# A change to a kernel

A Trainium2 kernel in raw Bass. Each change is traced through the code before it is run; then its result is given, and at the end why.

## The inputs

The reference program's inputs, by name, type and shape:

~~~text
x: float32 [4, 256, 256]
itok_BxS_13_99985: int32 [4, 256]
ctx_2048: float32 [4, 256, 256]
L0_attn_Wq: float32 [256, 256]
L0_attn_Wk: float32 [256, 256]
L0_attn_Wv: float32 [256, 256]
L0_attn_Wb: float32 [256, 16]
L0_attn_bb: float32 [16]
L0_attn_Wo: float32 [256, 256]
L0_ffn_router_weight: float32 [16, 256]
L0_ffn_router_bias: float32 [16]
L0_ffn_gate_up_proj: float32 [16, 256, 512]
L0_ffn_gate_up_proj_bias: float32 [16, 512]
L0_ffn_down_proj: float32 [16, 256, 256]
L0_ffn_down_proj_bias: float32 [16, 256]
L1_attn_wqkv: float32 [768, 256]
L1_attn_wg: float32 [256, 256]
L1_attn_wo: float32 [256, 256]
L1_attn_gn_weight: float32 [4]
L1_attn_gn_bias: float32 [4]
L1_xattn_w: float32 [256]
L1_xattn_u: float32 [256]
L1_ffn_sim_matrix: float32 [256, 32]
L1_ffn_gates: float32 [32]
L1_ffn_w_q: float32 [32, 64, 256]
L1_ffn_w_k: float32 [32, 64, 256]
L1_ffn_w_v: float32 [32, 64, 256]
L1_ffn_o_weights: float32 [32, 64, 256]
~~~

## The kernel

This version passes the check below. Parts that the changes do not touch are left out, as marked.

~~~python
from contextlib import ExitStack
import numpy as np
import concourse.bass as bass
from concourse import mybir
from concourse.alu_op_type import AluOpType as ALU
ACT = mybir.ActivationFunctionType
F32 = mybir.dt.float32
BF16 = mybir.dt.bfloat16
F32R = mybir.dt.float32r
I32 = mybir.dt.int32
AX = mybir.AxisListType.X
P = 128
# ... lines 13 to 15 left out
H, D = 16, 16
NP = H // 2
# ... lines 18 to 24 left out
class Link:
    def __init__(self, eng, sem, per, it):
        self.eng, self.sem, self.per, self.it, self.n = eng, sem, per, it, 0
    def __call__(self, ins, behind=0):
        self.n += 1
        ins.then_inc(self.sem, 1)
        self.eng.wait_ge(self.sem, self.it * self.per + self.n - behind)
    def wait(self):
        self.eng.wait_ge(self.sem, self.it * self.per + self.n)
    def close(self):
        assert self.n == self.per, ("links", self.n, self.per)
def apart(eng, passed):
    eng.sem_inc(passed, 1)
def deferred(eng, stage, norm):
    stage(0, False)
    with eng.Fori(1, NB) as b:
        stage(b, True)
# ... lines 42 to 80 left out
def build(nc, io, consts, out, debug=None):
    with ExitStack() as ctx:
# ... lines 83 to 95 left out
        def layer(run, stage):
            run(nc, io, consts, bank, g, out)
            if debug != stage or stage == "all":
                return True
            with nc.semaphore("finish") as finish, nc.Block() as block:
                @block.sync
                def _(sp):
                    sp.dma_start(out.rearrange("b (t p) c -> p b t c", p=P), g["xn"][:]).then_inc(finish, 16)
                    sp.wait_ge(finish, 16)
# ... lines 105 to 107 left out
        with ExitStack() as early:
# ... lines 109 to 111 left out
            with ExitStack() as later:
# ... lines 113 to 116 left out
                for run, stage in ((layer1_retention, "attn1"), (layer1_recurrence, "wkv"), (layer1_mixed_experts, "all")):
                    if not layer(run, stage):
# ... lines 119 to 123 left out
        return ctx.enter_context(nc.semaphore(f"{tag}_{name}"))
    def dram(name, shape, dt=F32):
        return nc.dram_tensor(f"{tag}_{name}", shape, dt, kind="Internal").ap()
    return sb, sem, dram
def layer0_attention(nc, io, consts, bank, g, out):
    with ExitStack() as ctx:
        layer0_attention_in(nc, io, consts, bank, g, *tools(nc, ctx, "l0a"))
def layer0_attention_in(nc, io, consts, bank, g, sb, sem, dram):
    ident, xn, xt, neg_half = (g[n] for n in ("ident", "xn", "xt", "neg_half"))
    identb, ready, passed = sb("identb", [P, P], BF16), g["ready"], g["passed"]
    rope = sb("rope", [P, TB, 2 * D])
    masks = sb("masks", [P, 4, 2 * P], BF16)
    eye32 = sb("eye32", [P, Q * Q])
    wqk = sb("wqk", [P, CC, 2 * C])
    wvb = sb("wvb", [P, CC, C + H])
    wo = sb("wo", [P, CC, C])
    bb = sb("bb", [P, H])
    x_in = sb("x_in", [P, TB, C])
    x_res = sb("x_res", [P, TB, C])
    xs_t = sb("xs_t", [P, CC, T])
    v_first = sb("v_first", [P, TB, H, D])
    v_next = sb("v_next", [P, TB, H, D])
    v = sb("v", [P, TB, H, D])
    beta = sb("beta", [P, TB, H])
    roped = sb("roped", [P, TB, 2 * C])
    ropet = sb("ropet", [P, TB, 2 * C])
    left = sb("left", [P, TB, 2 * H, 6, D], BF16)
    right = sb("right", [P, TB, H, 6, D], BF16)
    left_t = sb("left_t", [99, 2, H, T], BF16)
    right_t = sb("right_t", [99, H, T], BF16)
    rowmax = sb("rowmax", [P, TB, 2, H])
    negmax = sb("negmax", [P, 2, H])
    nmf = sb("nmf", [P, TB, 2, H])
    nmr = sb("nmr", [P, TB, 2, H])
    nm3 = sb("nm3", [P, TB, 2, 3, H], BF16)
    nm_t = sb("nm_t", [96, T], BF16)
    e_nat = sb("e_nat", [P, H, 3 * P])
    e_t = sb("e_t", [P, 2, H, 3 * P])
    den = sb("den", [P, 2, H])
    gain = sb("gain", [P, 2, H])
    gtmp = sb("gtmp", [P, 2, H])
    gain_next = sb("gain_next", [P, 2 * H])
    gain_rows = sb("gain_rows", [P, Q])
    diag = sb("diag", [P, 2 * H, Q])
    low = sb("low", [P, Q, Q])
    inv = sb("inv", [P, Q, Q])
    invt = sb("invt", [P, 2, 136])
    inv_t = sb("inv_t", [P, 2, H, Q])
    u1 = sb("u1", [P, TB, H, 2 * D])
    rhs = sb("rhs", [P, H, D])
    rden = sb("rden", [P, TB, H])
    maskf = e_nat[:].rearrange("p h c -> p (h c)")[:, 0:8 * P]
    o_t = g["ct"][:].rearrange("p b k t -> p (b k t)")[:, 0:4 * T].rearrange("p (a t) -> p a t", a=4)
    o_nat = g["ct"][:, 2].rearrange("p k t -> p (k t)").rearrange("p (t c) -> p t c", t=TB)
    on_t = g["ct"][:, 3]
    consts_in, x_loaded, x_res_in, moved = (sem(n) for n in ("consts_in", "x_loaded", "x_res_in", "moved"))
    xt_psum, xt_sbuf = sem("xt_psum"), sem("xt_sbuf")
    qkv_psum, v_sbuf, part_s = sem("qkv_psum"), sem("v_sbuf"), sem("part_s")
    beta_s, stack_s = sem("beta_s"), sem("stack_s")
    turned, turned_act, turned_dve = sem("turned"), sem("turned_act"), sem("turned_dve")
    scores, neg_s, e_nat_s, max_q = sem("scores"), sem("neg_s"), sem("e_nat_s"), sem("max_q")
    nm3_s, nmt_psum, nmt_sbuf, nm_rows = sem("nm3_s"), sem("nmt_psum"), sem("nmt_sbuf"), sem("nm_rows")
    e_t_s = sem("e_t_s")
    diag_s, inv_s = sem("diag_s"), sem("inv_s")
    res_psum, rhs_s, sol_psum, sol_s = sem("res_psum"), sem("rhs_s"), sem("sol_psum"), sem("sol_s")
    o_psum, o_sbuf, ot_psum, onat_s, on_psum, on_sbuf, wo_psum = (sem(n) for n in (
        "o_psum", "o_sbuf", "ot_psum", "onat_s", "on_psum", "on_sbuf", "wo_psum"))
    project_link, front_link, back_link, setup_s = (sem(n) for n in ("project_link", "front_link", "back_link", "setup_s"))
    TURNS = 3 * TB * 2
    TURN_BANKS = (5, 0, 1, 2)
    SLOT = (0, 2, 4)
    NG = 2
    HG = H // NG
    SOLVE_BANK = (6, 7)
    STEPS = TB * NQ
    DESCENT = (0, 4, 7, 10, 13, 16, 19, 22, 25, 28, Q - 1)
    PROJECT_LINKS, FRONT_LINKS, BACK_LINKS = 5, 143, 16
    norm = Norm(nc, g, sb, bank(6), 0)
    x_dram = io["x"].rearrange("b (t p) c -> b p t c", p=P)
    BESIDE_SOLVE = ((("turn", 2),), (("scores", 0),), (("scores", 1),), (("scores", 2),), (("scores", 3),), (("scores", 4),),
# ... lines 204 to 209 stand in the diff
            eng = stages.pop("eng")
            def go(name, *at):
                if name in stages:
                    stages[name](*at)
            def beside_solve(i, stage, third):
                for name, *at in stage:
                    if name != "project":
                        go(name, i, *at)
                    elif third:
                        go(name, i + 1, *at)
            def body(b, second=True, third=True):
                if second:
                    go("turn", b + 1, 0)
                    go("turn", b + 1, 1)
                for c in range(STEPS):
                    for half, name in ((0, "residual"), (1, "solution")):
                        go(name, b, c)
                        if second:
                            beside_solve(b + 1, BESIDE_SOLVE[2 * c + half], third)
                go("outputs", b, 0)
                if second:
                    after_scores(b + 1, third, lambda n: n in BESIDE_NUMERATORS and go("outputs", b, 1 + BESIDE_NUMERATORS.index(n)))
                else:
                    for n in range(1, 5):
# ... lines 234 to 253 stand in the diff
            body(NB - 1, second=False)
        @block.sync
        def _(sp):
            sp.dma_start(x_in[:], x_dram[0]).then_inc(x_loaded, 16)
            sp.dma_start(ident[:], consts["ident"]).then_inc(consts_in, 16)
            for n, name in enumerate(("L0_attn_Wq", "L0_attn_Wk")):
                sp.dma_start(wqk[:, :, n * C:(n + 1) * C], io[name].rearrange("(k p) n -> p k n", p=P)).then_inc(consts_in, 16)
            sp.dma_start(wvb[:, :, 0:C], io["L0_attn_Wv"].rearrange("(k p) n -> p k n", p=P)).then_inc(consts_in, 16)
            sp.dma_start(wvb[:, :, C:C + H], io["L0_attn_Wb"].rearrange("(k p) n -> p k n", p=P)).then_inc(consts_in, 16)
            sp.dma_start(rope[:], consts["rope"]).then_inc(consts_in, 16)
            sp.dma_start(maskf, consts["masks"]).then_inc(consts_in, 16)
            sp.dma_start(eye32[:], consts["eye32"]).then_inc(consts_in, 16)
            sp.dma_start(wo[:], io["L0_attn_Wo"].rearrange("(k p) n -> p k n", p=P)).then_inc(consts_in, 16)
            sp.dma_start(bb[:], io["L0_attn_bb"].rearrange("(a h) -> a h", a=1).broadcast_to([P, H])).then_inc(consts_in, 16)
            def residual(b, c):
                if c == 0:
                    sp.wait_ge(norm.turn_s, b + 1)
                    sp.dma_start(x_res[:], x_dram[b]).then_inc(x_res_in, 16)
            def weigh(i):
                if type(i) is not int or i < NB - 1:
                    sp.wait_ge(xt_psum, i + 1)
                    sp.dma_start(x_in[:], x_dram[i + 1]).then_inc(x_loaded, 16)
            def invert(i, third):
                sp.wait_ge(nmt_sbuf, i + 1)
                for k in range(2):
                    sp.dma_start(left_t[96:99, k, :, :], nm_t[48 * k:48 * k + 48, :]).then_inc(nm_rows, 16)
            run(eng=sp, residual=residual, weigh=weigh, invert=invert)
        @block.scalar
        def _(act):
            act.wait_ge(consts_in, 16 * 10)
            nc.scalar.copy(masks[:].rearrange("p a b -> p (a b)"), maskf).then_inc(setup_s, 1)
            nc.scalar.copy(identb[:], ident[:]).then_inc(setup_s, 1)
            act.sem_inc(norm.xt_s, 1)
            def project(i, n):
                if n == 0:
                    act.wait_ge(xt_psum, i + 1)
                    nc.scalar.copy(xs_t[:].rearrange("p a b -> p (a b)"), bank(0)).then_inc(xt_sbuf, 1)
                elif n == 2:
                    act.wait_ge(beta_s, i + 1)
                    if type(i) is not int or i:
                        act.wait_ge(moved, 2 * i - 1)
                    for t in range(TB):
                        cp = nc.scalar.copy(v_first[:, t].rearrange("p h d -> p (h d)"), bank(3 + t)[:, 0:C])
                    cp.then_inc(v_sbuf, 1)
                elif n == 3:
                    for k in range(2):
                        act.wait_ge(part_s, i * 3 + k + 1)
                        for s in SLOTS[k][1:]:
                            for t in range(TB):
                                cp = nc.scalar.copy(left[:, t, :, s, :], left[:, t, :, SLOTS[k][0], :])
                    cp.then_inc(stack_s, 1)
            def turn(i, n):
                for gr in (4 * n, 4 * n + 2):
                    act.wait_ge(turned, i * TURNS + gr + 1)
                    turn_out(nc.scalar.copy, gr, left_t, right_t, bank, TURN_BANKS).then_inc(turned_act, 1)
            def weigh(i):
                act.wait_ge(e_nat_s, i * NP + NP)
                for q in range(NQ):
                    src = e_nat[Q * q:Q * q + Q, :, P:3 * P].rearrange("r h (s c) -> r s h c", s=2)[:, :, :, Q * q:Q * q + Q]
                    cp = nc.scalar.copy(diag[Q * q:Q * q + Q].rearrange("r (s h) j -> r s h j", s=2), src)
                cp.then_inc(diag_s, 1)
            def scores_(i, n):
                if n < 4:
                    for p in (2 * n, 2 * n + 1):
                        act.wait_ge(neg_s, i * NP + p + 1)
                        for h in (2 * p, 2 * p + 1):
                            sc = bank(SLOT[p % 3] + h % 2)
                            for s, (lo, hi) in enumerate(((0, 2 * P), (2 * P, 3 * P))):
                                ex = nc.scalar.activation(e_nat[:, h, lo:hi], sc[:, lo:hi], ACT.Exp, scale=0.25,
                                                          bias=negmax[:, s, h:h + 1], accum_out=den[:, s, h:h + 1])
                        ex.then_inc(e_nat_s, 1)
            def solution(i, c):
                t, q = divmod(c, NQ)
                for gr in range(NG):
                    act.wait_ge(sol_psum, i * 16 + c * NG + gr + 1)
                    nc.scalar.copy(u1[Q * q:Q * q + Q, t, HG * gr:HG * gr + HG, 0:D],
                                   bank(SOLVE_BANK[gr])[Q * q:Q * q + Q, 0:HG * D].rearrange("p (h d) -> p h d", d=D)).then_inc(sol_s, 1)
            def invert(i, third):
                act.wait_ge(nmt_psum, i + 1)
                nc.scalar.copy(nm_t[:], bank(2).bitcast(BF16)[0:96, 0:T]).then_inc(nmt_sbuf, 1)
            def numerators(i, n):
                for m in (2 * n, 2 * n + 1):
                    k, p = divmod(m, NP)
                    act.wait_ge(scores, i * 4 * NP + 2 * NP + m + 1)
                    src = bank(SLOT[(m + 2 * NP) % 3], 2).rearrange("p (h c) -> p h c", h=2)[:, :, 0:3 * P]
                    nc.scalar.activation(e_t[:, k, 2 * p:2 * p + 2, :], src, ACT.Exp, scale=0.25).then_inc(e_t_s, 1)
            def outputs(b, n):
# ... lines 341 to 343 left out
                elif n == 2:
                    act.wait_ge(on_psum, b + 1)
                    nc.scalar.copy(on_t.rearrange("p a b -> p (a b)"), bank(6)).then_inc(on_sbuf, 1)
                elif n == 4:
                    norm.scalar(act, b)
            run(eng=act, project=project, turn=turn, scores=scores_, weigh=weigh, solution=solution, invert=invert,
                numerators=numerators, outputs=outputs)
        @block.vector
        def _(dve):
# ... lines 353 to 358 left out
            def project(i, n):
# ... lines 360 to 379 left out
                elif n == 3:
# ... lines 381 to 397 left out
            def scores_(i, n):
                if n >= 0:
                    for m in (2 * n, 2 * n + 1):
                        k, p = divmod(m, NP)
                        dve.wait_ge(scores, i * 4 * NP + m + 1)
# ... lines 403 to 415 left out
                    blink.it, blink.n = b, 0
                    return
                t, q = divmod(c, NQ)
                rows = slice(Q * q, Q * q + Q)
                for gr in range(NG):
                    hs = slice(HG * gr, HG * gr + HG)
                    dve.wait_ge(res_psum, b * 14 + (c - 1) * NG + gr + 1)
                    src = bank(SOLVE_BANK[gr])[rows, 0:HG * D].rearrange("p (h d) -> p h d", d=D)
                    gn = gain[rows, 1 - t, hs].rearrange("p (h a) -> p h a", a=1).broadcast_to([Q, HG, D])
                    blink(nc.vector.tensor_tensor(rhs[rows, hs, :], src, gn, ALU.mult))
                    nc.vector.tensor_tensor(rhs[rows, hs, :], rhs[rows, hs, :], v[rows, t, hs, :], ALU.add).then_inc(rhs_s, 1)
            def weigh(i):
                dve.wait_ge(e_nat_s, i * NP + NP)
                flink(nc.vector.tensor_scalar(gtmp[:], den[:], 0.0, None, ALU.is_equal))
                flink(nc.vector.tensor_tensor(gtmp[:], gtmp[:], den[:], ALU.add))
                flink(nc.vector.reciprocal(gtmp[:], gtmp[:]))
                flink(nc.vector.scalar_tensor_tensor(out=gain_next[:].rearrange("p (s h) -> p s h", s=2), in0=gtmp[:], scalar=-1.0,
                                                     in1=beta[:], op0=ALU.mult, op1=ALU.mult))
                flink(nc.vector.transpose(gain_rows[:], gain_next[:]))
            def invert(i, third):
                flink(nc.vector.tensor_copy(gain[:].rearrange("p s h -> p (s h)"), gain_next[:]))
                dve.wait_ge(max_q, i * NP + NP)
                for s in range(2):
                    ts = nc.vector.tensor_scalar(nmf[:, 1 - s], rowmax[:, s], FLOOR, -1.0, ALU.max, ALU.mult)
                flink(ts)
                flink(nc.vector.tensor_copy(nm3[:, :, :, 0, :], nmf[:]))
                flink(nc.vector.tensor_tensor(nmr[:], nmf[:], nm3[:, :, :, 0, :], ALU.subtract))
                flink(nc.vector.tensor_copy(nm3[:, :, :, 1, :], nmr[:]))
                nc.vector.tensor_tensor(nm3[:, :, :, 2, :], nmr[:], nm3[:, :, :, 1, :], ALU.subtract).then_inc(nm3_s, 1)
            def descend(i, n):
                if n == 0:
                    flink(nc.vector.tensor_copy(inv[:].rearrange("p k r -> p (k r)"), eye32[:]))
                    dve.wait_ge(diag_s, i + 1)
                    flink(nc.vector.transpose(low[:].rearrange("p r j -> p j r"), diag[:].rearrange("p g j -> p j g")))
                    flink(nc.vector.tensor_tensor(low[:], low[:], gain_rows[:].rearrange("p (r a) -> p r a", a=1).broadcast_to([P, Q, Q]),
                                                  ALU.mult))
                for j in range(DESCENT[n], DESCENT[n + 1]):
                    k, mid = j + 1, (j + 1 + Q) // 2
                    parts = [(lo, hi, tmp) for lo, hi, tmp in ((j + 1, mid, invt[:, 0]), (mid, Q, invt[:, 1])) if hi > lo]
                    if len(parts) == 1:
                        flink.wait()
                    for op in (0, 1):
                        for lo, hi, tmp in parts:
                            tmp = tmp[:, 0:k * (hi - lo)].rearrange("p (k r) -> p k r", k=k)
                            part = inv[:, 0:k, lo:hi]
                            if op:
                                ins = nc.vector.tensor_tensor(part, part, tmp, ALU.add)
                            else:
                                col = low[:, lo:hi, j:j + 1].rearrange("p r a -> p a r").broadcast_to([P, k, hi - lo])
                                ins = nc.vector.tensor_tensor(tmp, inv[:, 0:k, j:j + 1].broadcast_to([P, k, hi - lo]), col, ALU.mult)
                            flink(ins, behind=len(parts) - 1)
                flink.wait()
                if n == 9:
                    nc.vector.transpose(inv_t[:].rearrange("p s h r -> p r (s h)"), inv[:].rearrange("p k r -> p r k")).then_inc(inv_s, 1)
            def outputs(b, n):
                if n == 1:
                    dve.wait_ge(ot_psum, b + 1)
                    ot = bank(6, 2).rearrange("p (t h d) -> p t h d", t=TB, h=H)
                    blink(nc.vector.reciprocal(rden[:], ot[:, :, :, D]))
                    nc.vector.tensor_tensor(o_nat.rearrange("p t (h d) -> p t h d", d=D), ot[:, :, :, 0:D],
                                            rden[:].rearrange("p t (h a) -> p t h a", a=1).broadcast_to([P, TB, H, D]), ALU.mult).then_inc(onat_s, 1)
                elif n == 3:
                    dve.wait_ge(wo_psum, b + 1)
                    dve.wait_ge(x_res_in, b * 16 + 16)
                    blink(nc.vector.tensor_tensor(norm.y[:].rearrange("p t c -> p (t c)"), bank(7), x_res[:].rearrange("p t c -> p (t c)"), ALU.add))
                    norm.vector(dve, b)
            run(eng=dve, project=project, turn=turn, scores=scores_, weigh=weigh, residual=residual, invert=invert,
                descend=descend, outputs=outputs)
            plink.close()
            flink.close()
            blink.close()
        @block.gpsimd
        def _(pool):
            pool.wait_ge(ready, 1)
            def invert(i, third):
                if type(i) is not int or i:
                    pool.wait_ge(sol_s, i * 16)
                else:
                    carry(0)
                pool.wait_ge(moved, 2 * i + 1)
                apart(pool, passed)
                nc.gpsimd.tensor_copy(v[:], v_next[:]).then_inc(moved, 1)
                if third:
                    pool.wait_ge(moved, 2 * i + 2)
                    carry(i + 1)
            def carry(i):
                pool.wait_ge(v_sbuf, i + 1)
                apart(pool, passed)
                nc.gpsimd.tensor_copy(v_next[:], v_first[:]).then_inc(moved, 1)
            def project(i, n):
                if n == 3:
                    for k in range(3):
                        pool.wait_ge(part_s, i * 3 + k + 1)
                        apart(pool, passed)
                        src = left[:, :, H:2 * H, SLOTS[k][0], :]
                        for s in SLOTS_B[k]:
                            cp = nc.gpsimd.tensor_copy(right[:, :, :, s, :], src)
                    cp.then_inc(stack_s, 1)
# ... lines 514 to 520 stand in the diff
            pe.wait_ge(setup_s, 4)
            pe.wait_ge(ready, 1)
            pe.sem_inc(norm.turn_s, 1)
            def free_slot(i, n):
                if n < NP:
                    pe.wait_ge(e_nat_s, i * NP + n + 1)
                elif n < 2 * NP:
                    pe.wait_ge(max_q, i * NP + n - NP + 1)
                else:
# ... lines 530 to 536 stand in the diff
                        for t in range(TB):
                            mm = nc.tensor.transpose(bank(0)[:, c * T + t * P:c * T + t * P + P], x_in[:, t, c * P:c * P + P], ident[:])
                    mm.then_inc(xt_psum, 1)
                elif n in (1, 2):
                    pe.wait_ge(xt_sbuf, i + 1)
                    for t in (n - 1,):
                        for w, dst in ((wqk, bank(1 + t)), (wvb, bank(3 + t)[:, 0:C + H])):
                            for c in range(CC):
                                mm = nc.tensor.matmul(dst, xs_t[:, c, t * P:t * P + P], w[:, c, :], start=(c == 0), stop=(c == CC - 1))
                            mm.then_inc(qkv_psum, 1)
            def turn(i, n):
                if n >= 0:
                    if n == 0 and (type(i) is not int or i):
                        pe.wait_ge(e_t_s, i * 2 * NP)
                    pe.wait_ge(stack_s, i * 2 + 2)
                    for gr in range(4 * n, 4 * n + 4):
                        a, t, hh = gr // 4, gr // 2 % 2, gr % 2
                        if gr >= 4:
                            done, m = (turned_act, turned_dve)[gr % 2], (gr - 4) // 2 + 1
                            pe.wait_ge(done, i * (TURNS // 2) + m)
                        dst = bank(TURN_BANKS[gr % 4]).bitcast(BF16)
                        for j in range(8):
                            h = 8 * hh + j
                            src = right[:, t, h] if a == 2 else left[:, t, (H if a == 0 else 0) + h]
                            mm = nc.tensor.transpose(dst[0:96, j * P:j * P + P], src.rearrange("p s d -> p (s d)"), identb[:])
                        mm.then_inc(turned, 1)
            def scores_(i, n):
                if n >= 0:
                    if n == 0:
                        pe.wait_ge(turned_act, i * (TURNS // 2) + TURNS // 2)
                        pe.wait_ge(turned_dve, i * (TURNS // 2) + TURNS // 2)
                    for m in (2 * n, 2 * n + 1):
                        k, p = divmod(m, NP)
                        if m >= 3:
                            free_slot(i, m - 3)
                        for h in (2 * p, 2 * p + 1):
                            dst = bank(SLOT[m % 3] + h % 2)
                            nc.tensor.matmul(dst[:, P:3 * P], identb[:], masks[:, k, :], start=True, stop=False, skip_group_check=True)
                            nc.tensor.matmul(dst[:, 0:2 * P], left_t[0:96, k, h, P:T], right_t[0:96, h, :], start=False, stop=True,
                                             skip_group_check=True)
                            mm = nc.tensor.matmul(dst[:, 2 * P:3 * P], left_t[0:96, k, h, 0:P], right_t[0:96, h, 0:P], start=False,
                                                  stop=True, skip_group_check=True)
                        mm.then_inc(scores, 1)
            def invert(i, third):
                if third:
                    pe.wait_ge(v_sbuf, i + 2)
                    pe.wait_ge(part_s, i * 3 + 4)
                pe.wait_ge(nm3_s, i + 1)
                for t in range(TB):
                    mm = nc.tensor.transpose(bank(2).bitcast(BF16)[0:96, t * P:t * P + P], nm3[:, t].rearrange("p k a h -> p (k a h)"), identb[:])
                mm.then_inc(nmt_psum, 1)
            def numerators(i, n):
                if n == 0:
                    pe.wait_ge(nm_rows, i * 32 + 32)
                for m in (2 * n, 2 * n + 1):
                    k, p = divmod(m, NP)
                    free_slot(i, 2 * NP + m - 3)
                    for h in (2 * p, 2 * p + 1):
                        dst = bank(SLOT[(m + 2 * NP) % 3] + h % 2)
                        two = dst[:, 0:4 * P].rearrange("p (a c) -> p a c", a=2)[:, :, 0:P]
                        nc.tensor.matmul(two, identb[:], masks[:, 2 + k, :].rearrange("p (a c) -> p a c", a=2), start=True, stop=False,
                                         skip_group_check=True)
                        nc.tensor.matmul(dst[:, 0:2 * P], right_t[:, h, 0:P], left_t[:, k, h, :], start=False, stop=True, skip_group_check=True)
                        mm = nc.tensor.matmul(dst[:, 2 * P:3 * P], right_t[:, h, P:T], left_t[:, k, h, P:T], start=False, stop=True,
                                              skip_group_check=True)
                    mm.then_inc(scores, 1)
            def residual(b, c):
                if c == 0:
                    pe.wait_ge(inv_s, b + 1)
                    pe.wait_ge(e_t_s, b * 2 * NP + 2 * NP)
                    pe.wait_ge(moved, 2 * b + 2)
                    return
                t, q = divmod(c, NQ)
                rows = slice(Q * q, Q * q + Q)
                for gr in range(NG):
                    pe.wait_ge(sol_s, b * 16 + (c - 1) * NG + gr + 1)
                    apart(pe, passed)
                    for i in range(HG):
                        h = HG * gr + i
                        dst = bank(SOLVE_BANK[gr])[rows, i * D:i * D + D]
# ... lines 617 to 637 left out
            def outputs(b, n):
# ... lines 639 to 646 left out
                elif n == 1:
# ... lines 648 to 652 left out
                elif n == 2:
# ... lines 654 to 658 left out
                elif n == 3:
# ... lines 660 to 665 left out
                elif n == 4:
                    norm.tensor(pe, b)
            run(eng=pe, project=project, turn=turn, scores=scores_, residual=residual, solution=solution,
                invert=invert, numerators=numerators, outputs=outputs)
# ... lines 670 to 674 left out
class Norm:
    def __init__(self, nc, g, sb, out_bank, before, links_before=None):
# ... lines 677 to 681 left out
        self.before = NB * before
        self.links_before = NB * (before if links_before is None else links_before)
# ... lines 684 to 728 left out
def layer0_experts_by_token_in(nc, io, bank, g, sb, sem, dram):
# ... lines 730 to 742 left out
    with nc.Block() as block:
# ... lines 744 to 749 left out
        def _(act):
# ... lines 751 to 753 left out
            def stage(b, before):
# ... lines 755 to 759 left out
            deferred(act, stage, lambda b: norm.scalar(act, b))
        @block.vector
        def _(dve):
# ... lines 763 to 775 left out
            def stage(b, before):
# ... lines 777 to 800 left out
            deferred(dve, stage, lambda b: norm.vector(dve, b))
# ... lines 802 to 806 left out
        def _(pe):
# ... lines 808 to 815 left out
            def stage(b, before):
# ... lines 817 to 833 left out
            deferred(pe, stage, lambda b: norm.tensor(pe, b))
# ... lines 835 to 856 left out
def layer0_experts_by_router_in(nc, io, consts, bank, g, sb, sem, dram):
# ... lines 858 to 887 left out
    def each_expert(eng, expert):
        expert(0, 0, True, False)
        expert(1, 1, False, False)
        with eng.Fori(1, E // 2 - 1) as it:
# ... lines 892 to 901 left out
    with nc.Block() as block:
# ... lines 903 to 910 left out
        def _(act):
            nc.scalar.copy(x_high[:], xt[:]).then_inc(x_high_s, 1)
            def high_weights(x, e, part):
                if part == 0:
                    act.wait_ge(w_in[e], (x - e) * 16 + 32)
                    if type(x) is not int or x > 1:
# ... lines 917 to 928 left out
            def expert(x, e, first, last):
# ... lines 930 to 934 left out
                for n in range(UNITS):
# ... lines 936 to 939 left out
                    elif not first:
# ... lines 941 to 950 left out
        def _(dve):
# ... lines 952 to 989 left out
            def expert(x, e, first, last):
# ... lines 991 to 1018 left out
                def finish(x, e):
# ... lines 1020 to 1024 left out
                if type(x) is not int or x:
# ... lines 1026 to 1033 left out
                if not first:
                    finish(x - 1, 1 - e)
# ... lines 1036 to 1043 left out
                if last:
                    finish(x, e)
# ... lines 1046 to 1080 left out
        def _(pe):
# ... lines 1082 to 1105 left out
            def expert(x, e, first, last):
                def project(n):
# ... lines 1108 to 1110 left out
                    for kind, done in ((0, gate_psum), (1, up_psum)):
                        col = slice(kind * F + w * P, kind * F + w * P + P)
                        for k in range(CC):
                            for a, b in ((w_high, x_high), (w_high, x_rest), (w_rest, x_high)):
                                mm = nc.tensor.matmul(bank(2 * (n % 2) + kind), a[:, e, k, col], b[:, k, part],
                                                      start=(k == 0 and b is x_high and a is w_high),
                                                      stop=(k == CC - 1 and a is w_rest))
                        mm.then_inc(done, 1)
                def down(x, e, k):
# ... lines 1120 to 1123 left out
                    for t in (2 * k, 2 * k + 1):
                        for w in range(2):
                            for a, b in ((hid_high, w_high), (hid_high, w_rest), (hid_rest, w_high)):
                                mm = nc.tensor.matmul(bank(4 + k)[:, t % 2 * C:t % 2 * C + C], a[:, w, t * P:t * P + P],
                                                      b[:, e, 2, w * C:w * C + C], start=(w == 0 and a is hid_high and b is w_high),
                                                      stop=(w == 1 and a is hid_rest))
                    mm.then_inc(down_psum, 1)
                pe.wait_ge(w_rest_s, x * 3 + 2)
                project(0)
# ... lines 1133 to 1135 left out
                for n in range(1, UNITS):
                    project(n)
# ... lines 1138 to 1170 left out
def layer1_retention_in(nc, io, consts, bank, g, sb, sem, dram):
# ... lines 1172 to 1194 left out
    def staged(eng, stage, norm):
        stage(0, False, True)
        with eng.Fori(1, NB - 1) as b:
            stage(b, True, True)
        stage(NB - 1, True, False)
        norm(NB - 1)
    with nc.Block() as block:
# ... lines 1202 to 1205 left out
        def _(act):
# ... lines 1207 to 1210 left out
            def stage(b, before, after):
# ... lines 1212 to 1226 left out
            staged(act, stage, lambda b: norm.scalar(act, b))
        @block.vector
        def _(dve):
            dve.wait_ge(c_in, 16 * 10)
            def stage(b, before, after):
# ... lines 1232 to 1292 left out
            staged(dve, stage, lambda b: norm.vector(dve, b))
        @block.gpsimd
        def _(pool):
            def stage(b, before, after):
# ... lines 1297 to 1300 left out
            staged(pool, stage, lambda b: norm.gpsimd(pool, b))
        @block.tensor
        def _(pe):
# ... lines 1304 to 1310 left out
            def project(b):
# ... lines 1312 to 1318 left out
            project(0)
            def stage(b, before, after):
# ... lines 1321 to 1345 left out
                if after:
                    project(b + 1)
# ... lines 1348 to 1356 left out
            staged(pe, stage, lambda b: norm.tensor(pe, b))
# ... lines 1358 to 1360 left out
def layer1_recurrence_in(nc, io, bank, g, sb, sem, dram):
# ... lines 1362 to 1374 left out
    with nc.Block() as block:
# ... lines 1376 to 1381 left out
        def _(act):
            def stage(b, before):
# ... lines 1384 to 1387 left out
            deferred(act, stage, lambda b: norm.scalar(act, b))
        @block.vector
        def _(dve):
# ... lines 1391 to 1396 left out
            def stage(b, before):
# ... lines 1398 to 1436 left out
            deferred(dve, stage, lambda b: norm.vector(dve, b))
        @block.gpsimd
        def _(pool):
            pool.wait_ge(c_in, 32)
            def stage(b, before):
# ... lines 1442 to 1449 left out
            deferred(pool, stage, lambda b: norm.gpsimd(pool, b))
        @block.tensor
        def _(pe):
            def stage(b, before):
# ... lines 1454 to 1460 left out
            deferred(pe, stage, lambda b: norm.tensor(pe, b))
# ... lines 1462 to 1480 left out
def layer1_mixed_experts_in(nc, io, consts, bank, g, out, sb, sem, dram):
# ... lines 1482 to 1506 left out
    with nc.Block() as block:
# ... lines 1508 to 1596 left out
        def _(pe):
            pe.wait_ge(mean_s, 1)
            for dst, lhs, rhs in ((bank(0)[0:NB, 0:E], mean, sim), (bank(0)[0:NB, E:2 * E], None, sim2),
                                  (bank(0)[0:NB, 2 * E:2 * E + 1], mean2, None)):
                for k in range(CC):
                    mm = nc.tensor.matmul(dst, ones[:] if lhs is None else lhs[:, k], ones[:, 0:1] if rhs is None else rhs[:, k],
# ... lines 1603 to 1647 left out
~~~

## The check

Each version is built for the chip and then run in the instruction-level simulator with its race detector on. The run must end, and the outputs must be finite and agree with the reference within bounds. A version can fail by a data race, a semaphore race, a deadlock, NaN or inf, wrong values, a read of memory that it has not written, or a refusal by the build. The simulator fills memory that was never written with NaN and refuses most reads of bytes that still belong to an earlier tile.

## Change 1, to the kernel above

~~~diff
--- before.py
+++ after.py
@@ -204,6 +204,7 @@
                     (("scores", 5), ("weigh",)), (("scores", 6),), (("scores", 7), ("descend", 0)),
                     (("project", 0), ("project", 1), ("descend", 1)), (("project", 2),), (("project", 3), ("descend", 2)),
                     (("descend", 3),), (("descend", 4),), (), ())
+    SCORED = 9
     BESIDE_NUMERATORS = (0, 1, 2, 5)
     with nc.Block() as block:
         def run(**stages):
@@ -234,20 +235,29 @@
                         go("outputs", b, n)
             def after_scores(i, third, beside=None):
                 go("invert", i, third)
+                go("descend", i, 5)
                 for n in range(NP):
                     if beside:
                         beside(n)
                     go("numerators", i, n)
-                    if 1 <= n < 6:
-                        go("descend", i, n + 4)
-                go("finish", i)
+                    if n < 4:
+                        go("descend", i, n + 6)
             for n in range(4):
                 go("project", 0, n)
             for n in range(2):
                 go("turn", 0, n)
-            for stage in BESIDE_SOLVE:
+            for stage in BESIDE_SOLVE[:SCORED]:
                 beside_solve(0, stage, True)
-            after_scores(0, True)
+            go("invert", 0, False)
+            go("descend", 0, 1)
+            for n in range(NP):
+                go("numerators", 0, n)
+                if n < 4:
+                    go("descend", 0, n + 2)
+            for n in range(4):
+                go("project", 1, n)
+                go("descend", 0, n + 6)
+            go("carry", 1)
             with eng.Fori(0, NB - 2) as b:
                 body(b)
             body(NB - 2, third=False)
@@ -514,7 +524,7 @@
             def outputs(b, n):
                 if n == 3:
                     norm.gpsimd(pool, b)
-            run(eng=pool, project=project, invert=invert, outputs=outputs)
+            run(eng=pool, project=project, invert=invert, carry=carry, outputs=outputs)
         @block.tensor
         def _(pe):
             pe.wait_ge(consts_in, 16 * 10)
@@ -530,7 +540,9 @@
                     pe.wait_ge(e_t_s, i * 2 * NP + n - 2 * NP + 1)
             def project(i, n):
                 if n == 0:
-                    if type(i) is not int or i:
+                    if type(i) is int and i == 1:
+                        pe.wait_ge(e_t_s, i * 2 * NP)
+                    elif type(i) is not int:
                         pe.wait_ge(max_q, i * NP)
                     pe.wait_ge(x_loaded, i * 16 + 16)
                     for c in range(CC):
~~~

### Trace

1. The diff, hunk by hunk.
- New constant `SCORED = 9`, used to cut `BESIDE_SOLVE`.
- `after_scores`: `descend 5` moves directly behind `invert`, `descend 6..9` beside numerators 0..3, and `go("finish", i)` goes.
- Prologue: `BESIDE_SOLVE[:9]`, `invert(0, False)`, `descend 1`, numerators 0..7 with `descend 2..5`, `project(1, 0..3)` with `descend 6..9`, then `carry(1)`.
- The pool's `run` gains `carry=carry` (`v_next`, `moved`).
- PE `project(1, 0)` waits `e_t_s >= 16` instead of `max_q >= 8`; integer i other than 1 does not wait. This touches PSUM banks 0 to 4.

2. Does the cut fall in the right place? Entries 0 to 8 of `BESIDE_SOLVE` are turn 2, scores 0..7, weigh and descend 0. Entry 9 starts `project`. So the prologue runs all scores, `weigh` and `descend 0`. The descents then run as 0, 1, 2..5, 6..9, each once. In a body, 0..4 come from `BESIDE_SOLVE` and 5..9 from `after_scores`. The 143 front links per image are unchanged. No `run` call passes `finish`, so its removal changes nothing.

3. Does the moved `descend` break a link? Each `descend` ends its links with `flink.wait()`. `invert` ends with an unlinked subtract writing `nm3` slot 2, which `descend` does not touch. `descend 9` writes `inv_t` at n = 3 instead of 5. Could PE still be reading the previous `inv_t`? DVE runs `outputs(b, 1)` at n = 0, waiting `ot_psum >= b + 1`, which PE produces after the solve of b. That closes it.

4. Do the new prologue semaphore values reach? `e_t_s` gets one increment per m, 8 stages of 2, so 16 for image 0. PE's `project(1, 0)` waits `1 * 2 * 8 = 16`, reached by Activation before its own `project(1, 0)`. `x_loaded >= 32` needs SP's `weigh(0)`, in entry 6, after `xt_psum >= 1`; it is already issued. In the loop, i is not an int, so `max_q` is waited as before. `project(0)` needs no wait. `body(NB - 2)` has `third=False`, so no project is traced. No deadlock appears.

5. PSUM. `project(1)` writes bank 0, then 1 to 4. Numerators used banks 0 to 5, all read by Activation's `Exp`, and `e_t_s >= 16` counts all of them. `invert(0, False)` drops the PE waits `v_sbuf >= 2` and `part_s >= 4`; these guarded bank 2 and its neighbours against `project(1)`, which now comes later. Bank 2 was last used by scores m = 13, and `nm3_s` follows DVE's `max_q >= 8`. Numerator 0 waits `nm_rows >= 32`, after `nmt_sbuf`. The banks close.

6. Next, `turn(1, ...)` and `scores(1, ...)` follow `project(1)`. `turn` waits `stack_s >= 4`, incremented after the Activation and Pool copies of image 1. Scores m = 1 writes banks 2 and 3; PE waits `turned_act >= 12`, and those increments sit behind Activation's `v_first` copies in its strict FIFO. The DVE readers of banks 1 to 4 stand in left-out lines, and prologue image 0 uses the same sequence. Nothing new shows.

7. Now `v_first`, `v_next`, `v` on Pool. New Pool order for the prologue:
- `carry(0)`: wait `v_sbuf >= 1`, copy `v_next <- v_first`, `moved` = 1.
- wait `moved >= 1`, copy `v <- v_next`, `moved` = 2.
- `third` is False, so the block with `pool.wait_ge(moved, 2 * i + 2)` and `carry(i + 1)` is skipped.
- `project(1, 3)`: waits `part_s >= 4, 5, 6`, copies into `right`, increments `stack_s`.
- `carry(1)`: wait `v_sbuf >= 2`, copy `v_next <- v_first`, `moved` = 3.
The old path put `wait moved >= 2` before `carry(1)`. Does another wait replace it?

8. Candidate paths. `v_sbuf = 2` comes from Activation's `project(1, 2)`, which waits `moved >= 2 * 1 - 1 = 1`. That covers `carry(0)` only, not the read of `v_next` that raises `moved` to 2. `part_s` comes from DVE in left-out lines; in the old order Pool's `project(1, 3)` preceded `invert(0)`, so DVE could not wait for `moved` there before raising `part_s`. The first printed wait for `moved >= 2` is PE's `residual(0, 0)`, later and not awaited by `carry(1)`. `stack_s` after the `right` copies is awaited by PE, not by Pool. `apart` only increments `passed` and waits for nothing.

9. Does Pool queue order suffice? The pair is a read of `v_next` by `v <- v_next` followed by a write of `v_next`. The Trainium skill (GPSIMD Engine Reference) states that an instruction's completion gates only waits on its semaphore and does not hold back the next Pool instruction. It also says each core works through its own 16 partitions in turn, so on the chip this same-partition pair is probably benign. The check, however, asks for two accesses that something orders, and no semaphore does. The `right` copies between them are not a wait. Whether the detector accepts queue order for a write after a read on Pool, the printed text does not settle. The kernel's other reuses of this kind (`inv`, the `invt` halves, `e_nat`) carry a semaphore path, and this one had an explicit wait.

10. Values afterwards: `moved` is 3 before `body(0)`. Pool's `invert(1)` waits `sol_s >= 16` and `moved >= 3`, copies `v`, then waits 4. Activation's `project(2, 2)` waits `moved >= 3`, which covers `carry(1)`. The counts agree, and data written in order would be right.

11. Weighing. Banks, links, counts and liveness close. The open place is `carry(1)` overwriting `v_next` with only `v_sbuf >= 2` awaited, while the copy reading `v_next` is known complete only at `moved >= 2`. The forecast is a race report on `v_next` in the prologue; the alternative is a pass, if queue order counts for this pair.

Verdict before the run: it fails with a data race (chance of passing: 34 in 100).

### Result

The version failed with a data race.

~~~text
RaceCondition: Single-core race (core 0)
WRITE(l0a_v_next) without proper synchronization with prior op READ(l0a_v_next) which is Pool instruction #12, but this WRITE is only synchronized with Pool instructions through #11.
Prior Instruction I-2548 :  PL TensorCopy out=[dt.float32@l0a_v_set:[[512, 128], [1, 512]]] in=[dt.float32@l0a_v_next_set:[[512, 128], [1, 512]]]  update:S[l0a_moved]++1
Current Instruction I-2563 :  PL TensorCopy out=[dt.float32@l0a_v_next_set:[[512, 128], [1, 512]]] in=[dt.float32@l0a_v_first_set:[[512, 128], [1, 512]]]  update:S[l0a_moved]++1
~~~

## Trying a fix

Steps 7 to 9 found it. The prior READ, I-2548, is the prologue's `v` copy, Pool #12; the WRITE, I-2563, is `carry(1)`, synchronized only through #11. `go("carry", 1)` bypasses the wait in `invert`; `carry` itself should hold it, covering every caller.

~~~diff
--- before.py
+++ after.py
@@ -507,7 +507,8 @@
                 nc.gpsimd.tensor_copy(v[:], v_next[:]).then_inc(moved, 1)
                 if third:
-                    pool.wait_ge(moved, 2 * i + 2)
                     carry(i + 1)
             def carry(i):
+                if type(i) is not int or i:
+                    pool.wait_ge(moved, 2 * i)
                 pool.wait_ge(v_sbuf, i + 1)
                 apart(pool, passed)
~~~

`carry(1)` now waits `moved >= 2`, raised by the `v` copy queued earlier on Pool, so no deadlock follows. Loop calls wait `2 * (i + 1)`, the same value as before; `carry(0)` waits for nothing. The third increment of `moved` is also ordered behind the second, which `residual(0, 0)` counts. The remaining risk is a second fault in left-out Vector lines around the moved `project(1)`; a pass is likely. Chance of passing: 84 in 100.

The patched version passed the check.

The pass confirms that a wait for `moved >= 2` in front of `carry(1)` closes the report and that no second fault lay behind it in the check. The patched version was not run on a chip. The patch cures the fault: the wait moves into `carry`, calls through `invert` keep their old count, and the moved descents and `project(1)` stay. The risk named in the left-out Vector lines did not show. The try's remark on `carry(0)` holds for `moved` only: that call still waits `v_sbuf >= 1`.

## Why change 1 failed

The rule comes from the message: for the checker, Pool queue order alone does not synchronize a write after a read between two Pool compute instructions such as these copies. Before the change, `pool.wait_ge(moved, 2 * i + 2)` in `invert` protected the overwrite.

By the Trainium skill (GPSIMD Engine Reference), a core starts the next instruction once its own share of the last is finished. Both copies cover the same 128 partitions from the same start, so each core overwrites only what it has read itself. So the pair should do no harm on a chip, though it was not run on one; the report shows what the checker requires.

The trace in hindsight. The forecast was right. Steps 7 and 8 decided it: the skipped wait, and `v_sbuf >= 2` reaching back only to `moved >= 1`. The result settles the doubt left open in step 9: the checker does not take Pool queue order for this write after a read. Step 9's view that the pair is probably benign on the chip fits the skill page but was not run. Steps 6 and 8 touch left-out DVE lines. Step 8 closes its part by argument, since a DVE wait for `moved >= 2` before `part_s` would have hung the old order. Step 6 leans partly on image 0 using the same sequence; the pass of the patched version shows no fault there.

To carry over. When a change calls a helper directly that used to run behind a wait in its caller, check whether the waits that remain in front of its write reach the last reader of the buffer it overwrites, also when that reader is on the same Pool queue.
